# A change to a kernel

A Trainium2 kernel in raw Bass for eight cores. Each change is traced through the code before it is run; then its result is given, and at the end why.

## The inputs

From the reference program:

~~~python
kernel_name = 'mk_seq_postln_d1_jaxref_1024_44a54b'
def setup_inputs(seed: int = 0):
    np.random.seed(seed)
    _w = jnp.asarray
    def _L0_attn_setup():
        import jax, jax.numpy as jnp
        import numpy as np
        import math
        B, T, D = (4, 2048, 1024)
        H = 16
        HD = D // H
        LAT = 128
        ROPE = 32
        EPS = 1e-06
        def rms_norm(x, g):
            rms = jnp.sqrt(jnp.mean(x * x, axis=-1, keepdims=True) + EPS)
            return g * (x / rms)
        key = jax.random.key(seed)
        ks = jax.random.split(key, 7)
        s = lambda fan_in: 1.0 / math.sqrt(fan_in)
        x = jax.random.normal(ks[0], (B, T, D), dtype=jnp.float32)
        Wq = jax.random.normal(ks[1], (D, D), dtype=jnp.float32) * s(D)
        Wkv = jax.random.normal(ks[2], (D, LAT), dtype=jnp.float32) * s(D)
        Wk = jax.random.normal(ks[3], (LAT, H * ROPE), dtype=jnp.float32) * s(LAT)
        Wv = jax.random.normal(ks[4], (LAT, H * (HD - ROPE)), dtype=jnp.float32) * s(LAT)
        Wo = jax.random.normal(ks[5], (D, D), dtype=jnp.float32) * s(D)
        q_g = jnp.ones((HD,), dtype=jnp.float32)
        k_g = jnp.ones((ROPE,), dtype=jnp.float32)
        return {'x': x, 'Wq': Wq, 'Wkv': Wkv, 'Wk': Wk, 'Wv': Wv, 'Wo': Wo, 'q_g': q_g, 'k_g': k_g}
    _L0_attn_in = _L0_attn_setup()
    def _L0_ffn_setup():
        import jax, jax.numpy as jnp
        import numpy as np
        HIDDEN = 1024
        INNER = 4096
        def _weight_quant(w):
            scale = 1.0 / jnp.clip(jnp.mean(jnp.abs(w)), 1e-05)
            wq = jnp.clip(jnp.round(w * scale), -1.0, 1.0) / scale
            return w + jax.lax.stop_gradient(wq - w)
        def _act_quant(x):
            scale = 127.0 / jnp.clip(jnp.max(jnp.abs(x), axis=-1, keepdims=True), 1e-05)
            xq = jnp.clip(jnp.round(x * scale), -128.0, 127.0) / scale
            return x + jax.lax.stop_gradient(xq - x)
        def _bitlinear(x, w):
            return jnp.einsum('bsi,oi->bso', _act_quant(x), _weight_quant(w))
        key = jax.random.key(seed)
        k0, k1, k2, k3 = jax.random.split(key, 4)
        x = jax.random.normal(k0, (4, 2048, HIDDEN), dtype=jnp.float32)
        w_gate = jax.random.normal(k1, (INNER, HIDDEN), dtype=jnp.float32) / np.sqrt(HIDDEN)
        w_up = jax.random.normal(k2, (INNER, HIDDEN), dtype=jnp.float32) / np.sqrt(HIDDEN)
        w_down = jax.random.normal(k3, (HIDDEN, INNER), dtype=jnp.float32) / np.sqrt(INNER)
        return {'x': x, 'w_gate': w_gate, 'w_up': w_up, 'w_down': w_down}
    _L0_ffn_in = _L0_ffn_setup()
    _d = {
        "L0_attn_x": _L0_attn_in["x"],
        "L0_attn_Wq": _L0_attn_in["Wq"],
        "L0_attn_Wkv": _L0_attn_in["Wkv"],
        "L0_attn_Wk": _L0_attn_in["Wk"],
        "L0_attn_Wv": _L0_attn_in["Wv"],
        "L0_attn_Wo": _L0_attn_in["Wo"],
        "L0_attn_q_g": _L0_attn_in["q_g"],
        "L0_attn_k_g": _L0_attn_in["k_g"],
        "L0_ffn_w_gate": _L0_ffn_in["w_gate"],
        "L0_ffn_w_up": _L0_ffn_in["w_up"],
        "L0_ffn_w_down": _L0_ffn_in["w_down"],
    }
    _x0 = _d["L0_attn_x"]
    _d["L0_attn_x"] = jax.random.normal(jax.random.fold_in(jax.random.key(seed), 1), (4, 4096, 1024), dtype=_x0.dtype)
    del _x0
    return _d
~~~

## The kernel

This version passes the check below. Parts that the changes do not touch are left out, as marked.

~~~python
import numpy as np
import concourse.bass as bass
import concourse.mybir as mybir
from contextlib import ExitStack
from concourse.bass_utils import run_bass_kernel_spmd
F32 = mybir.dt.float32
BF16 = mybir.dt.bfloat16
FP8 = mybir.dt.float8e4
I8 = mybir.dt.int8
AF = mybir.ActivationFunctionType
ALU = mybir.AluOpType
AX = mybir.AxisListType.X
MAGIC = float(np.float32(1.5 * 2 ** 23))
T = 4096
D = 1024
OWN = 2048
INNER = 4096
NPT = 3
LAG = 2
NW = 4
QW = 2
KEEP = (5, 7, 4)
RATE = 8.0
T_LOAD = (3.5, 6.0, 4.8)
EARLY = 3
QMM = ([(0, c) for c in range(4)], [(0, c) for c in range(4, 8)] + [(1, c) for c in range(8)])
W_UP = [s for io in range(8) for s in (io, 8 + io)]
W_DOWN = [16 + s for s in range(8)]
class Group:
    def __init__(self, bank, before, late):
        self.done = 0
        self.bank = bank
        self.before = before
        self.out = before + 1
        self.late = late
class Banks:
    def __init__(self, count, ids):
        self.count = count
        self.ids = list(ids)
        self.late = set()
        self.held = set()
        self.i = 0
    def take(self):
        for _ in self.ids:
            b = self.ids[self.i % len(self.ids)]
            self.i += 1
            if b not in self.held:
                self.held.add(b)
                g = Group(b, self.count[b], b in self.late)
                self.count[b] += 1
                return g
        raise RuntimeError("no bank is free")
    def give(self, g):
        self.held.discard(g.bank)
class HSet:
    def __init__(self, index):
        self.index = index
        self.read = [0, 0]
        self.down = [0, 0]
        self.stored = [0, 0]
        self.loads = [0, 0]
        self.fresh = [True, True]
        self.e_fresh = [True, True]
class Plan:
    def __init__(self):
        self.steps = []
        self.count = {b: 0 for b in range(8)}
        self.count["group"] = 0
        self.ring = Banks(self.count, (6, 7))
        self.wready = {}
        self.build()
    def add(self, kind, **of):
        self.steps.append((kind, of))
    def finish(self, g):
        self.count["group"] += 1
        g.done = self.count["group"]
    def build(self):
        add, ring, count = self.add, self.ring, self.count
# ... lines 79 to 92 left out
        stored = [0, 0, 0]
# ... lines 94 to 97 left out
        def may_hold(k, it):
            kind, a, j = it
            if k >= 9:
                return kind == "sum" and (a == 0 and j < 16 - KEEP[0] or a == 1 and j < EARLY)
            if k == 8:
                return kind == "sum" and a == 0
            if a == 1 and kind == "sum" and j < EARLY and st["proj"]:
                return False
            return a < 2 or k in (1, 3, 4, 7) or kind == "sum" and j < 16 - KEEP[2]
# ... lines 107 to 121 left out
        def item_due(lead=2.0):
            if st["item"] >= len(order):
                return False
            it = order[st["item"]]
            if it[0] == "keep":
                return st["dve"] <= st["now"] + lead
            return it in due and due[it] <= st["now"] + lead and st["dve"] <= st["now"] + lead
        def stream_half():
            if st["half"]:
                st["half"].pop()()
            elif st["item"] < len(order):
                stream_step(True)
        def stream_step(split=False):
            if st["half"]:
                st["half"].pop()()
            if st["item"] >= len(order):
                return
            if st["mean"] is not None and not st["proj"]:
                g = ring.take()
                add("mean", a=st["mean"], g=g)
                self.finish(g)
                ring.give(g)
                st["mean"] = None
            it = order[st["item"]]
            st["item"] += 1
            kind, a, b = it
            prefetch()
            k, m = slot_of[it if kind != "keep" else ("sum", a, b)]
            used[k] += 1
            eng = "ACT" if kind == "sum" and b % 2 and st["acts"] else "DVE"
            if eng == "DVE":
                st["dve"] = max(st["dve"], st["now"]) + (2.3 if kind == "sum" else 2.8)
            if kind == "sum":
                add("sum", a=a, b=b, k=k, m=m, eng=eng, abs=st["abs"])
                if eng == "ACT":
                    st["abs"] = (k, used[k])
                else:
                    st["dsum"] = (k, used[k])
                if b == 15:
                    add("wsum", a=a, abs=st["abs"], dsum=st["dsum"])
                    st["mean"] = a
            else:
                n = st["q"]
                add("qscale", a=a, k=k, m=m, n=n)
                st["q"] += 1
            if (kind != "sum" or b < 16 - KEEP[a]) and k in lend:
                slots.append(k)
            prefetch()
            if kind in ("keep", "quant"):
                def clip(use=used[k]):
                    o = n % 3
                    add("quant", k=k, n=n, o=o, stored=stored[o], use=use)
                    stored[o] += 1
                    add("qstore", a=a, b=b, n=n)
                    slab = 8 * a + b // 2
                    if slab in half:
                        self.wready[slab] = tuple(stored)
                    half.add(slab)
                if split:
                    st["half"].append(clip)
                else:
                    clip()
        half = set()
        def lend_slots(ks):
            for k in ks:
                lend.add(k)
                slots.append(k)
            prefetch()
        def withdraw(ks):
            for k in ks:
                lend.discard(k)
                if k in slots:
                    slots.remove(k)
        def take_back(ks):
            withdraw(ks)
            while any(slot_of[it][0] in ks for it in order[st["item"]:] if it in slot_of):
                stream_step()
# ... lines 199 to 203 left out
        def use(b):
            g = Group(b, count[b], False)
            count[b] += 1
            return g
        def latent(c5):
            g = use("p1")
            add("lat", c5=c5, g=g)
            self.finish(g)
            add("kvout", c5=c5, g=g, read=kv_read.get(c5 - 2, 0))
            self.kv[c5] = g
            x_read[c5] = g.done
        def square(g):
            i = n_sq[0] % 4
            n_sq[0] += 1
            add("square", g=g, i=i, read=sq_read[i])
            return i, n_sq[0]
        def query_norm(q):
            g = Group(q["g"].bank, 0, False)
            add("bdq", g=q["g"], i=q["sq"][0], ordinal=q["sq"][1])
            self.finish(g)
            sq_read[q["sq"][0]] = g.done
            add("lnexpq", g=q["g"], done=g.done, n=q["n"])
# ... lines 226 to 297 left out
        def flush():
            while post:
                post.pop(0)()
        def wo_ln1(ti):
            def project(fh):
                g = ring.take()
                add("wo", ti=ti, fh=fh, g=g)
                self.finish(g)
                ring.give(g)
                self.wo_out[2 * ti + fh] = g
            def store():
                add("store1", ti=ti)
                ln_done[0] = ti + 1
            def next_xo():
                if 0 < ti < 15:
                    add("xoload", ti=ti + 1)
# ... lines 314 to 316 left out
        def wo_step(n):
            while wo_pend and n:
                n -= 1
                w = wo_pend.pop(0)
                if w:
                    w()
        def wo_turn(left):
            if not ffn_on[0] or not in_up[0] or len(wo_pend) >= 2 * left - 4:
                wo_step(2)
        in_up = [False]
        recips = []
        def recip():
            if recips:
                add("recip", g16=recips.pop(0))
        def after_den(of):
            add("pv", **of)
            if of["sc"] == of["smax"] - 1:
                if of["gi"] == 0:
                    wo_step(1000)
                g16 = 4 * of["tc"] + of["gi"]
                add("chain", g16=g16)
                recips.append(g16)
# ... lines 339 to 393 left out
        tg_free, hq_n = [None, None], [0, 0]
        xqT_read = [0, 0]
        fetched, factored, n_u, n_q = set(), set(), [0], [0]
        blocks, normed, n_r = [0], [0], [0]
        def wslot(n):
            return more["order"][(n - more["first"]) % len(more["order"])]
        def more_w(new):
            n, old = nwl[0], more["order"]
            more["order"] = new + [wslot(n + k) for k in range(len(old))]
            more["first"] = n
        def ahead():
            return len(more["order"])
        def load_w(upto):
            while nwl[0] < min(upto, len(wlist)):
                n = nwl[0]
                k = wslot(n)
                while wlist[n] not in self.wready:
                    stream_step()
                add("wload", slab=wlist[n], k=k, read=w_read[k], first=w_landed[k] == 0,
                    used=tuple(used))
                w_landed[k] += 1
                w_of[n] = (k, w_landed[k])
                nwl[0] += 1
        def try_prologue(u):
            if u < 8 and u not in fetched and ln_done[0] >= 2 * u + 2:
                add("fetch", u=u, read=xqT_read[u % 2])
                fetched.add(u)
            if u < 8 and u in fetched and u not in factored:
                add("factors", u=u)
                factored.add(u)
            return u < 8 and u in fetched
        def put_stores():
            while later:
                later.pop(0)()
        later = []
        def up(u, hs, tiles, between=(), early=None):
            between = list(between)
            order_up = [(io, i) for io in range(8) for i in tiles]
# ... lines 432 to 467 left out
                        def silu(k=k, g=g, t=n_u[0]):
                            add("silu", k=k, g=g, t=t)
                            ring.give(g)
# ... lines 471 to 474 left out
                def rest(k=k, g=gs[1], g0=gs[0], i=i, io=io):
                    half = io // 2 - 2
                    stored = hs.stored[half] if hs.index < 2 and i == 1 and io >= 4 else 0
                    add("rest", u=u, i=i, io=io, k=k, g=g, g0=g0, hs=hs.index, read=hs.read[i],
                        down=hs.down[i], stored=stored, half=half, first=hs.fresh[i])
                    ring.give(g)
# ... lines 481 to 490 left out
        def tile_parts(u, hs, i):
            out = {}
            n_r[0] += 1
            r = n_r[0]
            def rounded(q):
                kq = n_q[0] % 2
                n_q[0] += 1
                hq_n[kq] += 1
                out[(i, q)] = (kq, hq_n[kq])
                add("qround", u=u, hs=hs.index, q=q, i=i, n=n_q[0] - 1, r=r)
            def stored(q):
                kq, turn = out[(i, q)]
                n = n_q[0] - 1
                add("qpart", u=u, hs=hs.index, q=q, i=i, kq=kq, n=n, turn=turn - 1,
                    down=hs.down[i], fresh=hs.e_fresh[i], r=r)
                if q == 3:
                    hs.read[i] = 2 * n_q[0]
                    hs.e_fresh[i] = False
            def first():
                add("scales", u=u, tiles=(i,))
                rounded(0)
            def later_part(q):
                stored(q)
                if q < 3:
                    rounded(q + 1)
            return [first] + [lambda q=q: later_part(q) for q in range(4)], out
        def quant_parts(u, hs, tiles, by_tile=False):
            out = {}
            n_r[0] += 1
            r = n_r[0]
            def part(q, i):
                kq = n_q[0] % 2
                n_q[0] += 1
                hq_n[kq] += 1
                add("qround", u=u, hs=hs.index, q=q, i=i, n=n_q[0] - 1, r=r)
                add("qpart", u=u, hs=hs.index, q=q, i=i, kq=kq, n=n_q[0] - 1, turn=hq_n[kq] - 1,
                    down=hs.down[i], fresh=hs.e_fresh[i], r=r)
                out[(i, q)] = (kq, hq_n[kq])
                if q == 3:
                    hs.read[i] = 2 * n_q[0]
                    if hs.index == 2:
                        hs.read = [2 * n_q[0]] * 2
                    hs.e_fresh[i] = False
            order = [(q, i) for i in tiles for q in range(4)] if by_tile else [
                (q, i) for q in range(4) for i in tiles]
            parts = [lambda q=q, i=i: part(q, i) for q, i in order]
            one = parts[0]
            parts[0] = lambda: (add("scales", u=u, tiles=tiles), one())
            return parts, out
        def down(u, hs, tiles, out, between=()):
            between = list(between)
            flush()
            evicted = {}
            for fh in range(2):
                acc = {i: ring.take() for i in tiles}
                for kk in range(4):
                    load_w(nw[0] + ahead())
                    w = w_of[nw[0]]
                    nw[0] += 1
                    for _ in range(2 if fh == 0 or len(tiles) == 1 else 0):
                        if between:
                            between.pop(0)()
                    if fh == 0 and kk == 3:
                        for i in tiles:
                            hs.loads[i] += 1
                            add("x1load", u=u, i=i, hs=hs.index, read=hs.read[1],
                                stored=hs.stored[i])
                    for i in tiles:
                        g = acc[i]
                        for part in range(2):
                            add("down", i=i, fh=fh, hs=hs.index, kk=kk, part=part, w=w, g=g,
                                ready=out[(i, kk)])
                            if part == 0:
                                flush()
                            else:
                                blocks[0] += 1
                                if kk == 3:
                                    add("evict", u=u, i=i, fh=fh, g=g, hs=hs.index,
                                        m=hs.loads[i], block=blocks[0])
                                    ring.give(g)
                                    evicted[(i, fh)] = g
                            yield 4
                    w_read[w[0]] = (0, blocks[0])
            for i in tiles:
                hs.down[i] = blocks[0]
            if hs.index < 2:
                hs.down = [blocks[0], 0]
            add("norm2", hs=hs.index, tiles=tiles, groups=evicted)
            def store(i, n):
                add("ystore", ti=2 * u + i, i=i, hs=hs.index, n=n)
                hs.stored[i] += 1
            for i in tiles:
                normed[0] += 1
                later.append(lambda i=i, n=normed[0]: store(i, n))
            yield 0
        def ffn():
# ... lines 587 to 589 left out
            while 320 - n_step[0] > 32:
# ... lines 591 to 597 left out
                in_up[0] = False
                while st["item"] < len(order) or st["half"]:
                    stream_step()
                while first:
                    first.pop(0)()
                second, out2 = tile_parts(u, setA, 1)
                yield from down(u, setA, (0,), out, second)
                yield from down(u, setA, (1,), out2)
                u += 1
            wlist[nw[0] + 16:] = (W_UP + W_DOWN) * (7 - u) + W_DOWN
# ... lines 608 to 656 left out
        for _ in ffn_it:
            pass
class Waits:
    def __init__(self, engine):
        self.engine = engine
        self.passed = {}
    def wait_ge(self, sem, value):
        if value > self.passed.get(id(sem), 0):
            self.passed[id(sem)] = value
            self.engine.wait_ge(sem, value)
def build_nc():
    nc = bass.Bass("TRN2", target_bir_lowering=False)
    dx = nc.dram_tensor("xt", [8, 128, 4096], F32, kind="ExternalInput").ap()
    dxo = nc.dram_tensor("xo", [OWN, D], F32, kind="ExternalInput").ap()
    dwq = nc.dram_tensor("wq", [4, 128, 2048], F32, kind="ExternalInput").ap()
    dwkv = nc.dram_tensor("wkv", [128, 1024], F32, kind="ExternalInput").ap()
    dwk = nc.dram_tensor("wk", [128, 512], F32, kind="ExternalInput").ap()
    dwv = nc.dram_tensor("wv", [128, 512], F32, kind="ExternalInput").ap()
    dwo = nc.dram_tensor("woef", [128, 4096], F32, kind="ExternalInput").ap()
    dwf = nc.dram_tensor("wffn", [24, 128, 4096], F32, kind="ExternalInput").ap()
    dgc = nc.dram_tensor("gcol", [128, 2], F32, kind="ExternalInput").ap()
    dgr = nc.dram_tensor("grow", [128, 64], F32, kind="ExternalInput").ap()
    dhf = nc.dram_tensor("hflag", [128, 1], F32, kind="ExternalInput").ap()
    dy = nc.dram_tensor("y", [OWN, D], F32, kind="ExternalOutput").ap()
    sW = nc.dram_tensor("scr_w", [24, 128, 1024], F32, kind="Internal").ap()
    sx1 = nc.dram_tensor("scr_x1", [OWN, D], F32, kind="Internal").ap()
    sxq = nc.dram_tensor("scr_xq", [OWN, D], BF16, kind="Internal").ap()
    P = Plan()
    steps = P.steps
    es = ExitStack()
    with es:
        sem = lambda n: es.enter_context(nc.semaphore(n))
        sb = lambda name, shape, dt: es.enter_context(nc.sbuf_tensor(name, shape, dt))
        psb = lambda name, shape, dt: es.enter_context(nc.psum_tensor(name, shape, dt))
# ... lines 691 to 718 left out
        R = sb("R", [128, 17408], F32)
        S = sb("S", [128, 8192], F32)
        rv = lambda a, n: R[:, a:a + n]
# ... lines 722 to 724 left out
        x1one = [rv(8192 + 1024 * k, 1024) for k in range(2)]
        wbuf4 = [rv(10240 + 1024 * k, 1024) for k in range(NW)]
        hm = [rv(14336 + 512 * k, 512) for k in range(2)]
        hq = [rv(15360 + 512 * k, 512).bitcast(BF16) for k in range(2)]
        tg = [rv(16384 + 512 * k, 512) for k in range(2)]
        fw = [rv(2048 * k, 2048) for k in range(8)] + [S[:, 4096:6144], S[:, 6144:8192]]
        fq4 = [qb[:, 512 * k:512 * k + 512] for k in range(3)]
        fq = [q.bitcast(FP8) for q in fq4]
# ... lines 733 to 741 left out
        xqT = [S[:, 1024 * k:1024 * k + 1024].bitcast(BF16) for k in range(2)]
        woef = S[:, 2048:4096].bitcast(BF16)
        r_t = [S[:, 4096:5120], sb("r_t1", [128, D], F32)[:]]
        n_t = S[:, 5120:6144]
        xq_t = S[:, 6144:6656].bitcast(BF16)
        outcT = S[:, 6656:7680].bitcast(BF16)
        dsb = S[:, 7680:8192]
        dT = S[:, 5120:5632]
        dTc = dT.rearrange("p (b r) -> p b r", r=32)
# ... lines 751 to 753 left out
        ab = lambda name, shape, dt: att.enter_context(nc.sbuf_tensor(name, shape, dt))
# ... lines 755 to 758 left out
        PT = [PTs[:, 2048 * k:2048 * k + 2048] for k in range(NPT)]
# ... lines 760 to 768 left out
        hqT = [[hAE, hA[0][:, 0:2048].bitcast(BF16)], [hBE, hB[0][:, 0:2048].bitcast(BF16)], h1T]
# ... lines 770 to 789 left out
        s_n1, s_q1 = sem("normed1"), sem("quantized1")
        s_xo = [sem("xo_in0"), sem("xo_in1")]
        s_x1 = [sem("x1_out0"), sem("x1_out1")]
        s_xq = sem("xq_out")
        s_xqT = [sem("xqT_in0"), sem("xqT_in1")]
        s_xs = sem("x_scales")
        s_wf = [sem(f"slab_in{k}") for k in range(NW + QW + 8)]
        s_th, s_r = sem("tanh"), sem("h_scales")
        s_hm, s_hq = sem("h_rounded"), sem("h_quantized")
        s_hT = [sem("hqT_in0"), sem("hqT_in1")]
        s_dn = sem("down_block")
        s_x1l = [[sem(f"x1_in{a}{i}") for i in range(2)] for a in range(3)]
        s_y = sem("normed2")
        s_Y = [[sem(f"y_out{a}{i}") for i in range(2)] for a in range(3)]
        def tensor_program(pe):
            w = Waits(pe)
            def empty(g):
                if g.late and g.bank < 4:
                    w.wait_ge(s_exp, 640)
                elif g.late:
                    w.wait_ge((s_den, s_pvc)[g.bank - 4], 16)
                elif not g.before:
                    w.wait_ge(s_pair["p3"], P.pair_uses[3])
                w.wait_ge(s_free[g.bank], g.before)
            for kind, o in steps:
# ... lines 815 to 879 left out
                elif kind == "score":
# ... lines 881 to 884 left out
                    else:
                        w.wait_ge(s_exp, 2 * n if o["split"] else 2 * n - 1 + o["pair"])
                    j0 = sc // 2
                    kc = ((2 * (j0 // 4) + sc % 2) * 4 + gi) * 512 + (j0 % 4) * 128
# ... lines 889 to 932 left out
                elif kind == "up":
                    g, u, i = o["g"], o["u"], o["i"]
                    k, m = o["w"]
                    if o["part"] == 0:
                        w.wait_ge(s_xqT[i], 16 * (u + 1))
                        w.wait_ge(s_wf[k], 16 * m)
                        empty(g)
                    for c in range(4 * o["part"], 4 * o["part"] + 4):
                        mm = pe.matmul(bank[g.bank],
                                       xqT[u % 2][:, i * 1024 + c * 128:i * 1024 + c * 128 + 128],
                                       wbuf[k][:, c * 512:(c + 1) * 512],
                                       start=(c == 0), stop=(c == 7))
                        if c == 7:
                            mm.then_inc(s_wk, 1)
                elif kind == "down":
# ... lines 948 to 950 left out
                    if o["part"] == 0:
                        w.wait_ge(s_wf[k], 16 * m)
                        w.wait_ge(s_hT[kq], 16 * turn)
                        if kk == 0:
                            empty(g)
                    for c in range(4 * o["part"], 4 * o["part"] + 4):
                        ic = kk * 8 + c
                        mm = pe.matmul(bank[g.bank],
                                       hqT[o["hs"]][i][:, ic * 128:ic * 128 + 128],
                                       wbuf[k][:, c * 512:(c + 1) * 512],
                                       start=(ic == 0), stop=(ic == 31))
                        if c == 7:
                            mm.then_inc(s_dn, 1)
        def scalar_program(act):
            w = Waits(act)
            n_th = 0
            for kind, o in steps:
# ... lines 968 to 981 left out
                elif kind == "lnexpq":
                    g, n = o["g"], o["n"]
                    w.wait_ge(s_wk, o["done"])
                    if n:
                        w.wait_ge(s_pair["p3" if n % 2 else "p2"], (n + 1) // 2)
                    act.activation(rsb[1], wide[g.bank][:, 512:1024], AF.Ln, bias=epsc[:, 0:1],
                                   scale=1.0 / 64.0).then_inc(s_ln, 1)
# ... lines 989 to 998 left out
                elif kind == "exp":
# ... lines 1000 to 1003 left out
                    if o["edge"] == 2:
                        w.wait_ge(s_sc, 2 * n + 2)
                        act.activation(PTr[n % NPT][:, :, stc:stc + 128],
                                       PSr[:, :, stc:stc + 128], AF.Exp,
                                       bias=hidM[:, 0:1]).then_inc(s_exp, 1 if stc < 384 else 2)
                        if stc < 384:
                            act.activation(PTr[n % NPT][:, :, stc + 128:512],
# ... lines 1011 to 1039 left out
        def vector_program(dve):
            w = Waits(dve)
            n_vec = 0
            n_agg = n_am = 0
            s_of, agg_of = {}, {}
            w.wait_ge(s_small, 48)
            dve.scalar_tensor_tensor(gq, gcol[:, 0:1], 0.125, gcol[:, 1:2],
# ... lines 1047 to 1052 left out
            dve.tensor_scalar_mul(negM, negM,
                                  -1.01 * 0.125 * 8.0 * float(np.sqrt(32.0))).then_inc(s_gq, 1)
            dve.tensor_scalar(hidM, hflag, 1.0, 1e4, ALU.subtract, ALU.mult).then_inc(s_gq, 1)
            w.wait_ge(s_gq, 5)
            dve.tensor_add(hidM, hidM, negM).then_inc(s_gq, 1)
            for kind, o in steps:
# ... lines 1059 to 1085 left out
                elif kind == "quant":
                    k, n, q = o["k"], o["n"], o["o"]
                    w.wait_ge(s_used[k], o["use"])
                    w.wait_ge(s_fqo[q], 16 * o["stored"])
                    dve.tensor_scalar(fq[q], fi, 1.0, None, ALU.min,
                                      saturate=False).then_inc(s_fi, 1)
# ... lines 1092 to 1146 left out
                elif kind == "stats1":
                    ti = o["ti"]
                    rt = r_t[ti % 2]
                    for hh in range(2):
                        g = P.wo_out[2 * ti + hh]
                        w.wait_ge(s_free[g.bank], g.out)
                        dve.bn_stats(st6[:, 6 * hh:6 * hh + 6],
                                     rt[:, hh * 512:hh * 512 + 512]).then_inc(s_vec, 1)
                        n_vec += 1
                    w.wait_ge(s_vec, n_vec)
# ... lines 1157 to 1165 left out
                elif kind == "quant1":
# ... lines 1167 to 1179 left out
                    dve.tensor_scalar_mul(sm[:, 2:3], sm[:, 1:2], 127.0).then_inc(s_vec, 1)
                    n_vec += 1
                    w.wait_ge(s_vec, n_vec)
                    dve.tensor_scalar(n_t, rt, sm[:, 2:3], MAGIC, ALU.mult,
                                      ALU.add).then_inc(s_vec, 1)
                    n_vec += 1
                    w.wait_ge(s_vec, n_vec)
                    w.wait_ge(s_xq, 16 * ti)
                    dve.tensor_scalar(xq_t, n_t, MAGIC, 127.0, ALU.subtract,
                                      ALU.min).then_inc(s_q1, 1)
                elif kind == "swgu":
                    w.wait_ge(s_wst, 4)
                    dve.scalar_tensor_tensor(swgu, swb[:, 0:1], 0.5, swb[:, 1:2], ALU.mult,
                                             ALU.mult).then_inc(s_vec, 1)
                    n_vec += 1
                elif kind == "factors":
                    u = o["u"]
                    sl = slice(2 * u, 2 * u + 2)
                    w.wait_ge(s_q1, 2 * u + 2)
                    dve.tensor_scalar_mul(xsC[:, sl], xsA[:, sl], 1.0 / 127.0).then_inc(s_vec, 1)
                    n_vec += 1
# ... lines 1201 to 1215 left out
                elif kind == "rest":
# ... lines 1217 to 1220 left out
                    w.wait_ge(s_hm, o["read"])
                    w.wait_ge(s_dn, o["down"])
                    w.wait_ge(s_Y[o["hs"]][o["half"]], 16 * o["stored"])
                    if o["first"] and o["hs"] == 0:
                        w.wait_ge(s_used[2 * i + io // 4], P.used[2 * i + io // 4])
                        w.wait_ge(s_wk, P.proj_done)
                    elif o["first"] and o["hs"] == 1:
                        w.wait_ge(s_pv, 320)
                    dve.tensor_mul(hh, tg[k], bank[g.bank]).then_inc(s_free[g.bank], 1)
                    w.wait_ge(s_free[g.bank], g.out)
                    p = 16 * (u % 2) + 8 * i + io
# ... lines 1232 to 1235 left out
                elif kind == "scales":
# ... lines 1237 to 1239 left out
                    sl = slice(2 * u + i0, 2 * u + i1)
                    w.wait_ge(s_vec, n_am)
                    dve.tensor_reduce(f(0), am[:, p + 8 * i0:p + 8 * i1].rearrange(
                        "p (i n) -> p i n", n=8), AX, ALU.max).then_inc(s_vec, 1)
# ... lines 1244 to 1261 left out
                    for i in o["tiles"]:
                        s_of[2 * u + i] = n_vec
                elif kind == "qpart":
                    n, kq = o["n"], o["kq"]
                    w.wait_ge(s_hT[kq], 16 * o["turn"])
                    for hh in range(2):
                        w.wait_ge(s_hm, 2 * n + hh + 1)
                        dve.tensor_scalar(hq[kq][:, hh * 512:hh * 512 + 512], hm[hh], MAGIC, 127.0,
                                          ALU.subtract, ALU.min).then_inc(s_hq, 1)
                elif kind == "evict":
                    g, u, i, a = o["g"], o["u"], o["i"], o["hs"]
                    half = x1[a][i][:, o["fh"] * 512:o["fh"] * 512 + 512]
                    p = 16 * (u % 2) + 8 + i
# ... lines 1275 to 1279 left out
                elif kind == "norm2":
                    xx = x1[o["hs"]]
                    for i in o["tiles"]:
                        p = 1 + i
                        for hh in range(2):
                            g = o["groups"][(i, hh)]
                            w.wait_ge(s_free[g.bank], g.out)
                            dve.bn_stats(st6[:, 12 * p + 6 * hh:12 * p + 6 * hh + 6],
                                         xx[i][:, hh * 512:hh * 512 + 512]).then_inc(s_vec, 1)
                            n_vec += 1
                        w.wait_ge(s_vec, n_vec)
# ... lines 1291 to 1294 left out
                    for i in o["tiles"]:
# ... lines 1296 to 1300 left out
        def gpsimd_program(pool):
# ... lines 1302 to 1321 left out
            for j in range(4):
# ... lines 1323 to 1326 left out
                done = pool.affine_select(at, at, [[0, 32]], ALU.is_ge, 0.0, base=32 * j + 31,
                                          channel_multiplier=-1)
                done.then_inc(s_const if j == 3 else s_bd, 1)
                if j < 3:
                    w.wait_ge(s_bd, 2 * j + 2)
            def factor(p):
                pool.tensor_scalar(mv[:, 4 * p + 3:4 * p + 4], mv[:, 4 * p + 1:4 * p + 2], 1e-5,
                                   None, ALU.add).then_inc(s_add, 1)
                w.wait_ge(s_add, n_agg)
                pool.tensor_tensor(mv[:, 4 * p + 2:4 * p + 3], mv[:, 4 * p + 3:4 * p + 4],
                                   mhalf, ALU.pow).then_inc(s_pw, 1)
            for kind, o in steps:
# ... lines 1339 to 1357 left out
                elif kind == "stats1":
                    n_agg += 1
                    w.wait_ge(s_agg, n_agg)
                    factor(0)
                elif kind == "norm2":
                    for i in o["tiles"]:
                        n_agg += 1
                        w.wait_ge(s_agg, n_agg)
                        factor(1 + i)
                elif kind == "qround":
# ... lines 1368 to 1372 left out
                    for hh in range(2):
                        cs = o["q"] * 1024 + hh * 512
                        w.wait_ge(s_hq, 2 * (n - 1) + hh + 1)
                        pool.tensor_scalar(hm[hh], hset[o["hs"]][i][:, cs:cs + 512],
                                           fs[:, p + 6 + i:p + 7 + i], MAGIC, ALU.mult,
                                           ALU.add).then_inc(s_hm, 1)
        def sync_program(sp):
            w = Waits(sp)
            sp.dma_start(out=gcol, in_=dgc).then_inc(s_small, 16)
            sp.dma_start(out=grow, in_=dgr).then_inc(s_small, 16)
            sp.dma_start(out=hflag, in_=dhf).then_inc(s_small, 16)
            stored = [[0, 0], [0, 0], [0, 0]]
            def load_xo(ti):
                sp.dma_start(out=r_t[ti % 2],
                             in_=dxo[ti * 128:ti * 128 + 128, :]).then_inc(s_xo[ti % 2], 16)
            for kind, o in steps:
                if kind == "load":
# ... lines 1390 to 1393 left out
                    w.wait_ge(s_wk, o["ready"])
                    sp.dma_start(out=fw[k], in_=src).then_inc(s_ld[k], 16)
                elif kind == "qstore":
                    a, b, n = o["a"], o["b"], o["n"]
# ... lines 1398 to 1404 left out
                elif kind == "store1":
                    ti = o["ti"]
                    w.wait_ge(s_n1, ti + 1)
                    sp.dma_start(out=sx1[ti * 128:ti * 128 + 128, :],
                                 in_=r_t[ti % 2]).then_inc(s_x1[ti % 2], 16)
                    w.wait_ge(s_q1, ti + 1)
                    sp.dma_start(out=sxq[ti * 128:ti * 128 + 128, :],
                                 in_=xq_t).then_inc(s_xq, 16)
                elif kind == "xoload":
                    ti = o["ti"]
                    w.wait_ge(s_x1[ti % 2], 16 * (ti // 2))
                    load_xo(ti)
                elif kind == "fetch":
                    u = o["u"]
                    w.wait_ge(s_xq, 16 * (2 * u + 2))
                    w.wait_ge(s_wk, P.proj_done)
                    w.wait_ge(s_wk, o["read"])
                    for i in range(2):
                        ti = 2 * u + i
                        sp.dma_start_transpose(
                            out=xqT[u % 2][:, i * 1024:(i + 1) * 1024].rearrange(
                                "p (c n) -> p c n", c=8),
                            in_=sxq[ti * 128:ti * 128 + 128, :]).then_inc(s_xqT[i], 16)
                elif kind == "wload":
                    k, slab = o["k"], o["slab"]
                    if o["first"] and k < NW:
# ... lines 1431 to 1441 left out
                    w.wait_ge(s_dn, o["read"][1])
                    sp.dma_start(out=wbuf4[k], in_=sW[slab]).then_inc(s_wf[k], 16)
                elif kind == "qpart":
                    q, i, kq, a = o["q"], o["i"], o["kq"], o["hs"]
                    w.wait_ge(s_hq, 2 * o["n"] + 2)
                    w.wait_ge(s_dn, o["down"])
                    if o["fresh"] and a == 0:
                        w.wait_ge(s_used[4], P.used[4])
                        w.wait_ge(s_wk, P.proj_done)
                    elif o["fresh"] and a == 1:
                        w.wait_ge(s_pv, 320)
                    sp.dma_start_transpose(
                        out=hqT[a][i][:, q * 1024:(q + 1) * 1024].rearrange(
                            "p (c n) -> p c n", c=8), in_=hq[kq]).then_inc(s_hT[kq], 16)
                elif kind == "x1load":
                    u, i, a = o["u"], o["i"], o["hs"]
                    ti = 2 * u + i
# ... lines 1459 to 1468 left out
            for a in range(3):
                for i in range(2):
                    w.wait_ge(s_Y[a][i], 16 * stored[a][i])
        s_bd = sem("bd_steps")
        with nc.Block() as blk:
# ... lines 1474 to 1479 left out
_NC_CACHE = None
def _get_nc():
    global _NC_CACHE
    if _NC_CACHE is None:
        _NC_CACHE = build_nc()
    return _NC_CACHE
def kernel(L0_attn_x, L0_attn_Wq, L0_attn_Wkv, L0_attn_Wk, L0_attn_Wv, L0_attn_Wo,
           L0_attn_q_g, L0_attn_k_g, L0_ffn_w_gate, L0_ffn_w_up, L0_ffn_w_down):
    x = np.asarray(L0_attn_x, dtype=np.float32)
    wq = np.asarray(L0_attn_Wq, dtype=np.float32)
    wq = np.ascontiguousarray(
        wq.reshape(D, 4, 4, 2, 32).transpose(0, 1, 3, 2, 4).reshape(D, D))
    fold = lambda a: np.ascontiguousarray(
        a.reshape(-1, 128, a.shape[1]).transpose(1, 0, 2).reshape(128, -1))
    wq = np.stack([fold(wq[:, 256 * gi:256 * gi + 256]) for gi in range(4)])
    wkv = fold(np.asarray(L0_attn_Wkv, dtype=np.float32))
# ... lines 1496 to 1501 left out
    gcol = np.ascontiguousarray(np.stack([np.tile(qg, 4), np.tile(kg, 4)], axis=1))
    grow = np.ascontiguousarray(np.tile(np.concatenate([qg, kg])[None, :], (128, 1)))
    wg = np.asarray(L0_ffn_w_gate, dtype=np.float32).T
    wu = np.asarray(L0_ffn_w_up, dtype=np.float32).T
    wd = np.asarray(L0_ffn_w_down, dtype=np.float32).T
    wffn = np.stack([fold(w[:, s * 512:(s + 1) * 512]) for w in (wg, wu) for s in range(8)]
                    + [fold(wd[k * 1024:(k + 1) * 1024, f * 512:(f + 1) * 512])
                       for f in range(2) for k in range(4)])
    in_maps = []
    for core in range(8):
        b, h = core // 2, core % 2
        blocks = x[b].reshape(16, 2, 128, D)
# ... lines 1514 to 1530 left out
~~~

## The check

Each version is built for the chip and then run in the instruction-level simulator with its race detector on. The run must end, and the outputs must be finite and agree with the reference within bounds. A version can fail by a data race, a semaphore race, a deadlock, NaN or inf, wrong values, a read of memory that it has not written, or a refusal by the build. The simulator fills memory that was never written with NaN and refuses most reads of bytes that still belong to an earlier tile. The race detector takes semaphore waits and drains, with what follows from them, as order. Queue order serves between TensorE's matmuls and transposes, except in the row-tile case below; on another engine it does not order a compute instruction's write after an earlier compute instruction's read, whatever the distance. It also counts as data races, when nothing orders them, two engines on one PSUM bank and 32-partition quadrant, reads included; two matmuls from different row tiles of one tiling mode into one bank and quadrant; and two Pool instructions in which different Q7 cores both read or both write the same 16 partitions, the cores being counted from each operand's start partition. A wait on an engine's compute instruction covers its earlier compute instructions. Most reads of SBUF or PSUM bytes last written under another tensor's name are refused, padding included.

## Change 1, to the kernel above

~~~diff
--- before.py
+++ after.py
@@ -501,19 +501,24 @@
             def stored(q):
                 kq, turn = out[(i, q)]
                 n = n_q[0] - 1
-                add("qpart", u=u, hs=hs.index, q=q, i=i, kq=kq, n=n, turn=turn - 1,
-                    down=hs.down[i], fresh=hs.e_fresh[i], r=r)
+                add("qpart", kq=kq, n=n, turn=turn - 1)
+                back.append(lambda: add("hload", hs=hs.index, q=q, i=i, kq=kq, n=n, turn=turn,
+                                        down=hs.down[i], fresh=fresh))
                 if q == 3:
                     hs.read[i] = 2 * n_q[0]
                     hs.e_fresh[i] = False
+            fresh, back = hs.e_fresh[i], []
             def first():
                 add("scales", u=u, tiles=(i,))
                 rounded(0)
             def later_part(q):
-                stored(q)
+                if q:
+                    back.pop()()
+                if q < 4:
+                    stored(q)
                 if q < 3:
                     rounded(q + 1)
-            return [first] + [lambda q=q: later_part(q) for q in range(4)], out
+            return [first] + [lambda q=q: later_part(q) for q in range(5)], out
         def quant_parts(u, hs, tiles, by_tile=False):
             out = {}
             n_r[0] += 1
@@ -523,8 +528,13 @@
                 n_q[0] += 1
                 hq_n[kq] += 1
                 add("qround", u=u, hs=hs.index, q=q, i=i, n=n_q[0] - 1, r=r)
-                add("qpart", u=u, hs=hs.index, q=q, i=i, kq=kq, n=n_q[0] - 1, turn=hq_n[kq] - 1,
-                    down=hs.down[i], fresh=hs.e_fresh[i], r=r)
+                n, turn = n_q[0] - 1, hq_n[kq]
+                if back:
+                    back.pop()()
+                add("qpart", kq=kq, n=n, turn=turn - 1)
+                back.append(lambda fresh=hs.e_fresh[i]: add(
+                    "hload", hs=hs.index, q=q, i=i, kq=kq, n=n, turn=turn, down=hs.down[i],
+                    fresh=fresh))
                 out[(i, q)] = (kq, hq_n[kq])
                 if q == 3:
                     hs.read[i] = 2 * n_q[0]
@@ -534,6 +544,8 @@
             order = [(q, i) for i in tiles for q in range(4)] if by_tile else [
                 (q, i) for q in range(4) for i in tiles]
             parts = [lambda q=q, i=i: part(q, i) for q, i in order]
+            back = []
+            parts.append(lambda: back.pop()())
             one = parts[0]
             parts[0] = lambda: (add("scales", u=u, tiles=tiles), one())
             return parts, out
@@ -598,10 +610,14 @@
                 in_up[0] = False
                 while st["item"] < len(order) or st["half"]:
                     stream_step()
-                while first:
+                second, out2 = tile_parts(u, setA, 1)
+                if u == 0:
                     first.pop(0)()
-                second, out2 = tile_parts(u, setA, 1)
-                yield from down(u, setA, (0,), out, second)
+                    first.pop(0)()
+                    yield -24
+                while u and first:
+                    first.pop(0)()
+                yield from down(u, setA, (0,), out, first + second)
                 yield from down(u, setA, (1,), out2)
                 u += 1
             wlist[nw[0] + 16:] = (W_UP + W_DOWN) * (7 - u) + W_DOWN
@@ -680,7 +696,8 @@
     dy = nc.dram_tensor("y", [OWN, D], F32, kind="ExternalOutput").ap()
     sW = nc.dram_tensor("scr_w", [24, 128, 1024], F32, kind="Internal").ap()
     sx1 = nc.dram_tensor("scr_x1", [OWN, D], F32, kind="Internal").ap()
-    sxq = nc.dram_tensor("scr_xq", [OWN, D], BF16, kind="Internal").ap()
+    sxq = nc.dram_tensor("scr_xq", [16, 128, D], BF16, kind="Internal").ap()
+    shq = nc.dram_tensor("scr_hq", [64, 128, D], BF16, kind="Internal").ap()
     P = Plan()
     steps = P.steps
     es = ExitStack()
@@ -725,7 +742,7 @@
         x1one = [rv(8192 + 1024 * k, 1024) for k in range(2)]
         wbuf4 = [rv(10240 + 1024 * k, 1024) for k in range(NW)]
         hm = [rv(14336 + 512 * k, 512) for k in range(2)]
-        hq = [rv(15360 + 512 * k, 512).bitcast(BF16) for k in range(2)]
+        hz = [rv(15360 + 512 * k, 512).bitcast(BF16) for k in range(2)]
         tg = [rv(16384 + 512 * k, 512) for k in range(2)]
         fw = [rv(2048 * k, 2048) for k in range(8)] + [S[:, 4096:6144], S[:, 6144:8192]]
         fq4 = [qb[:, 512 * k:512 * k + 512] for k in range(3)]
@@ -744,6 +761,13 @@
         r_t = [S[:, 4096:5120], sb("r_t1", [128, D], F32)[:]]
         n_t = S[:, 5120:6144]
         xq_t = S[:, 6144:6656].bitcast(BF16)
+        hq = xq_t
+        xz = S[:, 5632:6144].bitcast(BF16)
+        apart = lambda z: z.rearrange("p (q t c) -> p c q t", q=4, c=8)
+        groups = lambda z: z.rearrange("p (a n) -> p a n", a=4)
+        turned = lambda d: d.rearrange("(a x) (q n) -> (x q) a n", a=4, q=4)
+        blocks = lambda z: z.rearrange("p (c q t) -> p c q t", q=4, t=32)
+        chunk = lambda z, c: z.rearrange("p (m c) -> p c m", c=8)[:, c]
         outcT = S[:, 6656:7680].bitcast(BF16)
         dsb = S[:, 7680:8192]
         dT = S[:, 5120:5632]
@@ -796,6 +820,8 @@
         s_wf = [sem(f"slab_in{k}") for k in range(NW + QW + 8)]
         s_th, s_r = sem("tanh"), sem("h_scales")
         s_hm, s_hq = sem("h_rounded"), sem("h_quantized")
+        s_hS = [sem("hz_out0"), sem("hz_out1")]
+        s_hz, s_xz = sem("h_transposed"), sem("x_transposed")
         s_hT = [sem("hqT_in0"), sem("hqT_in1")]
         s_dn = sem("down_block")
         s_x1l = [[sem(f"x1_in{a}{i}") for i in range(2)] for a in range(3)]
@@ -939,7 +965,7 @@
                         empty(g)
                     for c in range(4 * o["part"], 4 * o["part"] + 4):
                         mm = pe.matmul(bank[g.bank],
-                                       xqT[u % 2][:, i * 1024 + c * 128:i * 1024 + c * 128 + 128],
+                                       chunk(xqT[u % 2][:, i * 1024:i * 1024 + 1024], c),
                                        wbuf[k][:, c * 512:(c + 1) * 512],
                                        start=(c == 0), stop=(c == 7))
                         if c == 7:
@@ -956,7 +982,7 @@
                     for c in range(4 * o["part"], 4 * o["part"] + 4):
                         ic = kk * 8 + c
                         mm = pe.matmul(bank[g.bank],
-                                       hqT[o["hs"]][i][:, ic * 128:ic * 128 + 128],
+                                       chunk(hqT[o["hs"]][i][:, kk * 1024:kk * 1024 + 1024], c),
                                        wbuf[k][:, c * 512:(c + 1) * 512],
                                        start=(ic == 0), stop=(ic == 31))
                         if c == 7:
@@ -1040,7 +1066,7 @@
         def vector_program(dve):
             w = Waits(dve)
             n_vec = 0
-            n_agg = n_am = 0
+            n_agg = n_am = n_hz = n_xz = 0
             s_of, agg_of = {}, {}
             w.wait_ge(s_small, 48)
             dve.scalar_tensor_tensor(gq, gcol[:, 0:1], 0.125, gcol[:, 1:2],
@@ -1180,13 +1206,17 @@
                     dve.tensor_scalar_mul(sm[:, 2:3], sm[:, 1:2], 127.0).then_inc(s_vec, 1)
                     n_vec += 1
                     w.wait_ge(s_vec, n_vec)
+                    w.wait_ge(s_xq, 16 * ti)
                     dve.tensor_scalar(n_t, rt, sm[:, 2:3], MAGIC, ALU.mult,
                                       ALU.add).then_inc(s_vec, 1)
                     n_vec += 1
                     w.wait_ge(s_vec, n_vec)
-                    w.wait_ge(s_xq, 16 * ti)
+                    w.wait_ge(s_hz, n_hz)
                     dve.tensor_scalar(xq_t, n_t, MAGIC, 127.0, ALU.subtract,
                                       ALU.min).then_inc(s_q1, 1)
+                    w.wait_ge(s_q1, ti + 1)
+                    dve.transpose(apart(xz), blocks(xq_t)).then_inc(s_xz, 1)
+                    n_xz += 1
                 elif kind == "swgu":
                     w.wait_ge(s_wst, 4)
                     dve.scalar_tensor_tensor(swgu, swb[:, 0:1], 0.5, swb[:, 1:2], ALU.mult,
@@ -1263,11 +1293,16 @@
                         s_of[2 * u + i] = n_vec
                 elif kind == "qpart":
                     n, kq = o["n"], o["kq"]
-                    w.wait_ge(s_hT[kq], 16 * o["turn"])
+                    w.wait_ge(s_hz, n_hz)
+                    w.wait_ge(s_xz, n_xz)
                     for hh in range(2):
                         w.wait_ge(s_hm, 2 * n + hh + 1)
-                        dve.tensor_scalar(hq[kq][:, hh * 512:hh * 512 + 512], hm[hh], MAGIC, 127.0,
+                        dve.tensor_scalar(hq[:, hh * 512:hh * 512 + 512], hm[hh], MAGIC, 127.0,
                                           ALU.subtract, ALU.min).then_inc(s_hq, 1)
+                    w.wait_ge(s_hq, 2 * n + 2)
+                    w.wait_ge(s_hS[kq], 16 * o["turn"])
+                    dve.transpose(apart(hz[kq]), blocks(hq)).then_inc(s_hz, 1)
+                    n_hz += 1
                 elif kind == "evict":
                     g, u, i, a = o["g"], o["u"], o["i"], o["hs"]
                     half = x1[a][i][:, o["fh"] * 512:o["fh"] * 512 + 512]
@@ -1407,9 +1442,8 @@
                     w.wait_ge(s_n1, ti + 1)
                     sp.dma_start(out=sx1[ti * 128:ti * 128 + 128, :],
                                  in_=r_t[ti % 2]).then_inc(s_x1[ti % 2], 16)
-                    w.wait_ge(s_q1, ti + 1)
-                    sp.dma_start(out=sxq[ti * 128:ti * 128 + 128, :],
-                                 in_=xq_t).then_inc(s_xq, 16)
+                    w.wait_ge(s_xz, ti + 1)
+                    sp.dma_start(out=sxq[ti], in_=xz).then_inc(s_xq, 16)
                 elif kind == "xoload":
                     ti = o["ti"]
                     w.wait_ge(s_x1[ti % 2], 16 * (ti // 2))
@@ -1421,10 +1455,8 @@
                     w.wait_ge(s_wk, o["read"])
                     for i in range(2):
                         ti = 2 * u + i
-                        sp.dma_start_transpose(
-                            out=xqT[u % 2][:, i * 1024:(i + 1) * 1024].rearrange(
-                                "p (c n) -> p c n", c=8),
-                            in_=sxq[ti * 128:ti * 128 + 128, :]).then_inc(s_xqT[i], 16)
+                        sp.dma_start(out=groups(xqT[u % 2][:, i * 1024:(i + 1) * 1024]),
+                                     in_=turned(sxq[ti])).then_inc(s_xqT[i], 16)
                 elif kind == "wload":
                     k, slab = o["k"], o["slab"]
                     if o["first"] and k < NW:
@@ -1442,17 +1474,20 @@
                     w.wait_ge(s_dn, o["read"][1])
                     sp.dma_start(out=wbuf4[k], in_=sW[slab]).then_inc(s_wf[k], 16)
                 elif kind == "qpart":
+                    n, kq = o["n"], o["kq"]
+                    w.wait_ge(s_hz, n + 1)
+                    sp.dma_start(out=shq[n], in_=hz[kq]).then_inc(s_hS[kq], 16)
+                elif kind == "hload":
                     q, i, kq, a = o["q"], o["i"], o["kq"], o["hs"]
-                    w.wait_ge(s_hq, 2 * o["n"] + 2)
+                    w.wait_ge(s_hS[kq], 16 * o["turn"])
                     w.wait_ge(s_dn, o["down"])
                     if o["fresh"] and a == 0:
                         w.wait_ge(s_used[4], P.used[4])
                         w.wait_ge(s_wk, P.proj_done)
                     elif o["fresh"] and a == 1:
                         w.wait_ge(s_pv, 320)
-                    sp.dma_start_transpose(
-                        out=hqT[a][i][:, q * 1024:(q + 1) * 1024].rearrange(
-                            "p (c n) -> p c n", c=8), in_=hq[kq]).then_inc(s_hT[kq], 16)
+                    sp.dma_start(out=groups(hqT[a][i][:, q * 1024:(q + 1) * 1024]),
+                                 in_=turned(shq[o["n"]])).then_inc(s_hT[kq], 16)
                 elif kind == "x1load":
                     u, i, a = o["u"], o["i"], o["hs"]
                     ti = 2 * u + i
@@ -1489,6 +1524,8 @@
     wq = np.asarray(L0_attn_Wq, dtype=np.float32)
     wq = np.ascontiguousarray(
         wq.reshape(D, 4, 4, 2, 32).transpose(0, 1, 3, 2, 4).reshape(D, D))
+    spread = lambda a: np.ascontiguousarray(
+        a.reshape(-1, 4, 32, a.shape[1]).transpose(2, 1, 0, 3).reshape(128, -1))
     fold = lambda a: np.ascontiguousarray(
         a.reshape(-1, 128, a.shape[1]).transpose(1, 0, 2).reshape(128, -1))
     wq = np.stack([fold(wq[:, 256 * gi:256 * gi + 256]) for gi in range(4)])
@@ -1504,8 +1541,8 @@
     wg = np.asarray(L0_ffn_w_gate, dtype=np.float32).T
     wu = np.asarray(L0_ffn_w_up, dtype=np.float32).T
     wd = np.asarray(L0_ffn_w_down, dtype=np.float32).T
-    wffn = np.stack([fold(w[:, s * 512:(s + 1) * 512]) for w in (wg, wu) for s in range(8)]
-                    + [fold(wd[k * 1024:(k + 1) * 1024, f * 512:(f + 1) * 512])
+    wffn = np.stack([spread(w[:, s * 512:(s + 1) * 512]) for w in (wg, wu) for s in range(8)]
+                    + [spread(wd[k * 1024:(k + 1) * 1024, f * 512:(f + 1) * 512])
                        for f in range(2) for k in range(4)])
     in_maps = []
     for core in range(8):
~~~

### Trace

1. The diff in order.
 - `tile_parts`: "qpart" loses its load fields; a new step "hload" is queued in `back` and emitted one part later; five later parts instead of four.
 - `quant_parts`: same split, with one closing part added.
 - `ffn`: `second` is built earlier; for u == 0 two parts of `first` run, then `yield -24`, and the rest goes into `down`.
 - DRAM: `sxq` becomes [16,128,D]; new `shq` [64,128,D].
 - SBUF views: `hz` takes the old `hq` bytes in R; `hq = xq_t`; `xz = S[:, 5632:6144]`; helper rearranges.
 - Semaphores: `s_hS[2]`, `s_hz`, `s_xz` are new.
 - PE: `lhsT` is now `chunk(...)`, step 8.
 - DVE: `quant1` and `qpart` gain a `transpose`; the `s_xq` wait moves up; the `s_hT` wait goes.
 - SP: plain DMAs replace the transposing ones; "qpart" stores, "hload" loads.
 - Host: `spread` replaces `fold` for `wffn`.

2. Does the layout still agree? `blocks(xq_t)` streams block (c,q) of 32 columns. The 32×32 transpose gives row 32a+t, element x = in[32a+x, 128c+32q+t]. `apart` places it at column 256q+8x+c. `turned` sends row 32a+t, columns 256q.., to partition 4t+q, group a. So `xqT[4t+q, 256a+8x+c]` = in[32a+x, 128c+32q+t]. `chunk(z, c)` picks 8m+c with m = 32a+x, which is row m. `spread` takes [c,q,t,n] to partition 4t+q, column 512c+n. The contraction index matches for every partition. First values: in[0,0] goes to partition 0, column 0; in[127,1023] has c=7, q=3, t=31, so partition 127, column 256·3+8·31+7=1023. Values hold; the down slabs follow the same form with `kk * 1024`.

3. Are the operands legal? `(x q)` merges: x steps 1024, q steps 256 with 4 values, so one step of 256 and 128 partitions. The DMA shapes are both [128,4,256] with 512-byte runs. SBUF partitions come only from dim 0, as the Trainium skill's SBUF page demands. The transposes are bf16, SBUF to SBUF, 32-wide blocks, [128,8,4,32] on both sides. The stationary operand has step 8, inside the TensorE page's range for column steps.

4. Does `xz` damage `n_t`? `n_t` is S[5120:6144], so `xz` is its upper half. For tile 0: `n_t` written, `s_vec` waited, `xq_t` written with `s_q1`, then `w.wait_ge(s_q1, ti + 1)` before the transpose into `xz`. The reader of `n_t` is finished. For tile 1, `w.wait_ge(s_xq, 16 * ti)` = 16 now stands before the `n_t` write; the store of `xz` waited for `s_xz` 1. Tile 15 waits for 240. This closes; `dT` at 5120:5632 is not overlapped. Lines 1167 to 1179 of `quant1` are left out and cannot be judged.

5. Can `hq` and `xq_t`, the same bytes, collide? `quant1` waits `s_hz` at `n_hz` before writing `xq_t`; `qpart` waits `s_hz` and `s_xz` before writing `hq`. Each transpose that read the bytes has then finished. The transpose itself waits `s_hq` 2n+2 or `s_q1`, as the Vector page needs for a same-engine read after write. Closed. Other FFN users of S[6144:6656] would be in left-out lines.

6. Is `hz[kq]` kept until stored? Part n waits `s_hS[kq]` for 16*(turn-1). For n=2, kq=0, turn=2, it waits for 16, the store of n=0. SP stores after `s_hz` n+1. `shq[n]` has 64 rows, one per part (16 tiles × 4), so no DRAM row is reused. SP's load of `shq[n]` waits `s_hS[kq]` 16*turn, which is the full store. Store n+2 cannot begin before store n has completed, so `s_hS` counts are unambiguous.

7. Does the plan build the parts in a workable order? `tile_parts`: part 0 scales, round 0; part 1 qpart 0, round 1; part 2 hload 0, qpart 1, round 2; then hload 1, qpart 2, round 3; hload 2, qpart 3; hload 3. For u == 0, assuming `first` is still whole (its filling is in left-out lines 591 to 597), two parts are run. At fh=0, kk=0 two more: hload 0 and hload 1 are emitted, then "down" kk=0 with `out[(0,0)]`. At kk=1, hload 2 and hload 3. Then six parts of `second`; ten of the sixteen turns are enough. No wait points forward in a cycle.

8. Who now limits `s_hT[kq]`? Formerly `w.wait_ge(s_hT[kq], 16 * o["turn"])` on DVE held part n until the load of n-2 had landed; since the next transposing DMA waited for `s_hq` of part n, at most one DMA per `s_hT[kq]` was in flight. That wait is removed, and `s_hS` is what replaces it. Question: does anything else order hload n+2 after the completion of hload n?

9. With n=0 and n=2, kq=0. SP issues hload 0 after `s_hS[0]` 16, `.then_inc(s_hT[0], 16)`. It goes on to store 1, hload 1, store 2. Store 2 waits `s_hz` 3; that transpose waits `s_hS[0]` 16 (store 0), `s_hm` and `s_hq`. Hload 2 waits `s_hS[0]` 32, `s_dn` at `down` and, when fresh, `s_used`, `s_wk` or `s_pv`. All are the producers of its own data or the earlier readers of the destination. None waits on `s_hT[0]`. The only printed wait left on `s_hT` is PE's `w.wait_ge(s_hT[kq], 16 * turn)`.

10. Could PE's reading still stand between? For kk=0, PE waits `s_hT[0]` ≥ 16; hload 2's own `down` wait does not name that matmul, being the count of the previous use of the set. So by hload 2's own waits, PE's wait for 16 does not hold it back. The DMA page says that DMAs on one queue have no FIFO completion, and that two in flight sharing a semaphore let the wait pass before the first has landed. The same question stands mid-run for n and n+2 inside any tile, and at the end for n=61 and n=63.

11. Does an intervening SP wait rescue it? Within one tile the steps between hload 0 and hload 2 include the stores, hload 1 and possibly `wload` or `x1load`. In the u == 0 case, hload 0 and 1 precede "down" kk=0 and hload 2 follows at kk=1; a weight load there can wait on blocks already done or on its slot's reader, and partly left-out lines 1431 to 1441 are not needed for `s_hT`. None of these steps waits on `s_hT`.

12. Weighing. Layout, buffers and operands close. The likely fault is the removed guard on `s_hT[kq]`: two loads increment one semaphore, and PE waits for the first one's 16. It does not depend on an unusual path, since each tile's four parts use each of the two semaphores twice. The remaining doubt is whether a left-out SP wait, or the detector's view of DMAs on one queue, orders them. The forecast is a semaphore race on `s_hT`.

Verdict before the run: it fails with a semaphore race (chance of passing: 30 in 100).

### Result

The version deadlocked.

~~~text
DeadlockException: Deadlock detected!
simulate(): machine quiescent with 5 timeline(s) still parked — deadlock:
  Core 0: PE is stuck at I-8884 (EventSemaphore, just before kernel.py:984): hqT_in1 (Sem203) is 496 and must be >= 512. Everything found on this core that adds to it has run; SP I-15803 (DMACopy, kernel.py:1489) is the last in program order.
  Core 0: SP is stuck at I-15822 (EventSemaphore, just before kernel.py:1501): normed2 (Sem211) is 14 and must be >= 15. DVE I-11973 (TensorScalarPtr, kernel.py:1333) would add 1, but comes 20 instructions after I-11953, where DVE is stuck; 1 more instruction would add to it.
  Core 0: ACT is stuck at I-15836 (EventSemaphore, just after kernel.py:1063): barrier_Pool_Activation_PE_DVE_SP_release (Sem97) is 0 and must be >= 1. PL I-15845 (EventSemaphore) would add 4, but comes 11 instructions after I-14716, where PL is stuck.
  Core 0: DVE is stuck at I-11953 (EventSemaphore, just before kernel.py:1313): down_block (Sem204) is 119 and must be >= 120. PE I-8892 (Matmult, kernel.py:984) would add 1, but comes 8 instructions after I-8884, where PE is stuck; 8 more instructions would add to it.
  Core 0: PL is stuck at I-14716 (EventSemaphore, just before kernel.py:1368): norm_stats (Sem167) is 30 and must be >= 31. DVE I-11965 (BNStatsAggregate, kernel.py:1326) would add 1, but comes 12 instructions after I-11953, where DVE is stuck; 1 more instruction would add to it.
~~~

## Trying a fix

PE lacks the last 16 of 512 on `hqT_in1`; nothing unrun adds them. DVE awaits `down_block` 120: 14 tiles give 112 blocks, and a two-tile `down` reaches tile 1, kk=3 after seven more. That block needs part n=63, kq=1, turn 32. `down` takes two parts at each kk of fh=0, eight in all; the closing `parts.append` makes nine, so the last "hload" is likely dropped in the `down` call that takes this list (its caller is left out). SP awaits `normed2` 15, Pool `norm_stats` 31, ACT the barrier: consequences. The eighth part must emit its own load, whoever consumes the list. Besides, a guard can be added on `s_hT[kq]`, after the question of step 10, and for plain loads into `s_xqT[i]` likewise; SP can wait for the preceding load's count.

~~~diff
--- before.py
+++ after.py
@@ -536,4 +536,6 @@
                     "hload", hs=hs.index, q=q, i=i, kq=kq, n=n, turn=turn, down=hs.down[i],
                     fresh=fresh))
+                if (q, i) == order[-1]:
+                    back.pop()()
                 out[(i, q)] = (kq, hq_n[kq])
                 if q == 3:
@@ -546,5 +548,4 @@
             parts = [lambda q=q, i=i: part(q, i) for q, i in order]
             back = []
-            parts.append(lambda: back.pop()())
             one = parts[0]
             parts[0] = lambda: (add("scales", u=u, tiles=tiles), one())
@@ -1456,4 +1457,5 @@
                     for i in range(2):
                         ti = 2 * u + i
+                        w.wait_ge(s_xqT[i], 16 * u)
                         sp.dma_start(out=groups(xqT[u % 2][:, i * 1024:(i + 1) * 1024]),
                                      in_=turned(sxq[ti])).then_inc(s_xqT[i], 16)
@@ -1480,4 +1482,5 @@
                 elif kind == "hload":
                     q, i, kq, a = o["q"], o["i"], o["kq"], o["hs"]
+                    w.wait_ge(s_hT[kq], 16 * (o["turn"] - 1))
                     w.wait_ge(s_hS[kq], 16 * o["turn"])
                     w.wait_ge(s_dn, o["down"])
~~~

Eight parts again suffice, and the eighth emits both its store and its load, so `hqT_in1` reaches 512. SP's added waits name only loads it issued earlier, so they close no cycle; each load's counts now follow the preceding load's on its semaphore. The open risk is an overlap of `hq` or `xz` in S with a buffer defined in left-out lines, which the deadlock may have hidden. A pass is somewhat more likely than not. Chance of passing: 66 in 100.

The patched version passed the check.

The run confirms that the last load is issued once the eighth part emits it; the patched version was not run on a chip. The patch cures the deadlock. "The eighth part must emit its own load" is one choice: `down` could drain `between` instead; it would still drop a surplus part silently. The last load of each `quant_parts` list loses its one-part delay, and SP now waits for earlier loads. The `s_hT` and `s_xqT` guards were not tested alone.

## Why change 1 failed

A deferred step exists only if some loop pops it. `down` takes a fixed number of parts and nothing in it drains the rest, so the length of `between` has to fit that number in each shape. Before the change the last part of `quant_parts` was an ordinary one whose "qpart" issued its own load, and its eight parts for two tiles fitted the eight turns of `down` exactly. The call that hands the last list to `down` is in left-out lines; that this loop dropped the ninth part is inferred from the missing load of n=63 and from the count. A chip would hang too (not run): the producer of the awaited count is never issued.

The trace in hindsight. Step 7 went wrong. It ran only `tile_parts` and counted "ten of the sixteen turns are enough", which holds for one tile, where `len(tiles) == 1` gives 16 turns. The two-tile case was never counted, though step 1 had noted "one closing part added" to `quant_parts`. "No wait points forward in a cycle" missed that a wait also fails when its producer is never emitted.

Step 10 even names the loads of "n=61 and n=63", but the load of n=63 is the one that is never issued. Step 12's "each tile's four parts use each of the two semaphores twice" holds for `tile_parts`; in the default order of `quant_parts` over two tiles, `n` alternates between the tiles, so one tile's four parts all use one semaphore.

Steps 8 to 12 forecast a race on `s_hT` instead. The dropped wait `w.wait_ge(s_hT[kq], 16 * o["turn"])` is real. The failing run reported no race, although it had issued all of those loads but that of n=63 without the guard. The Trainium skill's DMA page warns about two DMAs in flight on one semaphore; the guard on SP keeps these loads apart.

To carry over. When a change makes a list of deferred steps longer, count the list against every loop that consumes it, in each shape (one tile and two), and check that the last element, here the only emitter of a load, is popped.
